# Graph attention over edges, node output layer and routed expert feed-forward

A Trainium2 kernel in raw Bass, and a series of changes to it. Each change is traced through the code, then its result is given.

`build` runs its phases in turn, each in its own `nc.Block()` with one instruction stream per engine and explicit semaphores between them: `prepare_weights`, `node_tables`, `edge_phase` for keys, `segment_softmax`, `edge_phase` for values, `node_output` and `experts`. The edge phases walk 40 groups of four edge tiles in pairs, with two slots `s` for the gathered tables, the edge features and `out`; group `j` is `2 * i + s`. Pool gathers rows by index and scatters results, the Tensor engine multiplies into PSUM, and the Vector and Scalar engines normalise, activate and fill `out`. `Chain` attaches an increment to each Vector instruction passed to it and waits for it before the next one, while DMA semaphores count 16 per transfer. The keys phase writes logits to `dram.logits`, and the values phase accumulates weighted rows into the four tables `dram.sums[t]`, with `out_done[t]` counting the scatters of each tile position in both phases.

## The inputs

The reference program's inputs, by name, type and shape:

~~~text
x: float32 [1250, 512]
src: int32 [20000]
dst: int32 [20000]
edge_attr_128: float32 [20000, 128]
L0_gnn_hk_W1: float32 [640, 512]
L0_gnn_hk_b1: float32 [512]
L0_gnn_hk_g: float32 [512]
L0_gnn_hk_be: float32 [512]
L0_gnn_hk_W2: float32 [512, 512]
L0_gnn_hk_b2: float32 [512]
L0_gnn_hv_W1: float32 [640, 512]
L0_gnn_hv_b1: float32 [512]
L0_gnn_hv_g: float32 [512]
L0_gnn_hv_be: float32 [512]
L0_gnn_hv_W2: float32 [512, 512]
L0_gnn_hv_b2: float32 [512]
L0_gnn_hq_W1: float32 [512, 512]
L0_gnn_hq_b1: float32 [512]
L0_gnn_hq_g: float32 [512]
L0_gnn_hq_be: float32 [512]
L0_gnn_hq_W2: float32 [512, 512]
L0_gnn_hq_b2: float32 [512]
L0_gnn_no_W1: float32 [1024, 512]
L0_gnn_no_b1: float32 [512]
L0_gnn_no_g: float32 [512]
L0_gnn_no_be: float32 [512]
L0_gnn_no_W2: float32 [512, 512]
L0_gnn_no_b2: float32 [512]
L0_ffn_Ws: float32 [512, 8]
L0_ffn_bs: float32 [8]
L0_ffn_W1: float32 [8, 512, 256]
L0_ffn_b1: float32 [8, 256]
L0_ffn_W2: float32 [8, 256, 512]
L0_ffn_b2: float32 [8, 512]
~~~

## The kernel

This version passes the check below. Parts that the changes do not touch are left out, as marked.

~~~python
from contextlib import ExitStack
import concourse.bass as bass
from concourse import mybir
ALU = mybir.AluOpType
ACT = mybir.ActivationFunctionType
AX = mybir.AxisListType
F32 = mybir.dt.float32
I32 = mybir.dt.int32
P = 128
NODES, D = 1250, 512
KC = D // P
NODE_ROWS = 125
NODE_TILES = NODES // NODE_ROWS
EDGES, EF = 20000, 128
EDGE_ROWS = 125
PADS = P - EDGE_ROWS
EDGE_TILES = EDGES // EDGE_ROWS
SUPER = 4
SUPERS = EDGE_TILES // SUPER
PLACES = EDGE_TILES * P
SPAN = PLACES // P
HEADS = 16
HEAD = D // HEADS
HALF = EDGE_TILES // 2
EXPERTS, FF = 8, 256
FC = FF // P
EPS = 1e-5
NEG = -1.0e38
T_P, T_SQ, TABLE_W = D, D + EF, D + EF + 4
Q_W = D + HEADS
L_W = HEADS + 4
SUM_W = D + HEADS
SUM_ROWS = 11 * P
SUM_TABLES = 4
assert NODE_TILES * NODE_ROWS == NODES and EDGE_TILES * EDGE_ROWS == EDGES and SUPERS * SUPER == EDGE_TILES
assert SUM_ROWS >= NODES + P
class Chain:
    def __init__(self, eng, sem, base=0):
        self.eng, self.sem, self.base, self.n = eng, sem, base, 0
    def __call__(self, instruction):
        self.n += 1
        instruction.then_inc(self.sem, 1)
        self.eng.wait_ge(self.sem, self.base + self.n)
class Memory:
    def __init__(self, nc, ctx, prefix):
        self.nc, self.ctx, self.prefix = nc, ctx, prefix
    def sb(self, name, shape, dtype=F32):
        return self.ctx.enter_context(self.nc.sbuf_tensor(f"{self.prefix}_{name}", shape, dtype))
    def ps(self, name, shape=(P, D)):
        return self.ctx.enter_context(self.nc.psum_tensor(f"{self.prefix}_{name}", list(shape), F32))
    def sem(self, name):
        return self.ctx.enter_context(self.nc.semaphore(f"{self.prefix}_{name}"))
def row_bc(vector):
    return vector.partition_broadcast(P)
# ... lines 55 to 57 left out
    link(dve.reciprocal(out, root))
    link(dve.tensor_tensor(tmp, out, out, ALU.mult))
    link(dve.tensor_tensor(tmp, tmp, var, ALU.mult))
    link(dve.tensor_scalar(tmp, tmp, -0.5, 1.5, ALU.mult, ALU.add))
    link(dve.tensor_tensor(out, out, tmp, ALU.mult))
RECIPROCAL_ROOT_LINKS = 5
def wait_here(eng, passed):
    eng.sem_inc(passed, 1)
def prepare_weights(nc, w, keep, dram):
    with ExitStack() as ctx:
        m = Memory(nc, ctx, "prep")
        cT_h = m.sb("cT_h", [P, 2, KC, D])
        cT_e = m.sb("cT_e", [P, 2, KC, EF])
        mean = m.sb("mean", [P, 3, 5])
# ... lines 72 to 79 left out
        same = m.sb("same", [P, 16, P])
        in_rank = m.sb("in_rank", [P, EDGE_TILES])
        flag = m.sb("flag", [P, EDGE_TILES])
        fill = m.sb("fill", [P, EDGE_TILES])
        fill_i = m.sb("fill_i", [P, EDGE_TILES], I32)
        pT = [m.ps(f"pT{i}") for i in range(2)]
        pE = [m.ps(f"pE{i}") for i in range(2)]
# ... lines 87 to 108 left out
        GROUPS = EDGE_TILES // 16
        block = ctx.enter_context(nc.Block())
        @block.sync
        def _(sp):
            for n, (x, tiles) in enumerate(nets):
                sp.dma_start(keep.w1[x][:, :, :], w[f"h{x}_W1"].rearrange("(r p) n -> p r n", p=P)).then_inc(loaded[n], 16)
            sp.dma_start(keep.x[:, :, :], w["x"].rearrange("(t p) n -> p t n", p=NODE_ROWS)).then_inc(keep.x_loaded, 16)
            sp.wait_ge(rows_ready, 2)
            for half in range(2):
                sp.dma_start(dram.dst_rows[half * HALF:(half + 1) * HALF, :], rows[:, half, 1, :]).then_inc(stored, 16)
            sp.wait_ge(stored, 32)
            for g in range(GROUPS):
                if g >= 2:
                    sp.wait_ge(drow_used, g - 1)
                src = dram.dst_rows[16 * g:16 * g + 16, :].rearrange("t p -> (t p)").partition_broadcast(P)
                sp.dma_start(drow[:, g % 2, :, :].rearrange("p t e -> p (t e)"), src).then_inc(drow_in[g % 2], 16)
            sp.wait_ge(zeroed, SUM_TABLES * 16)
        @block.scalar
        def _(act):
# ... lines 128 to 131 left out
            for x, _ in nets:
                act.dma_start(keep.b1[x][:, :], row_bc(w[f"h{x}_b1"])).then_inc(small, 16)
                act.dma_start(keep.be[x][:, :], col(w[f"h{x}_be"]), allow_slow_non_contiguous=True).then_inc(small, 16)
            for n, (x, _) in enumerate(nets[:2]):
                act.dma_start(keep.g[x][:, :], row_bc(w[f"h{x}_g"])).then_inc(small, 16)
                act.dma_start(b_col[:, n, :], col(w[f"h{x}_b1"]), allow_slow_non_contiguous=True).then_inc(small, 16)
            act.dma_start(keep.g_col_q[:, :], col(w["hq_g"]), allow_slow_non_contiguous=True).then_inc(small, 16)
            act.dma_start(keep.b2q[:, :], row_bc(w["hq_b2"])).then_inc(small, 16)
            act.dma_start(keep.b2k[:, :], row_bc(w["hk_b2"])).then_inc(small, 16)
            act.wait_ge(consts, 1)
            for t in range(SUM_TABLES):
# ... lines 143 to 156 left out
        def _(pool):
            pool.memset(zero[:, :], 0.0).then_inc(consts, 1)
            pool.memset(keep.ident[:, :], 0.0).then_inc(pool_own, 1)
            pool.memset(earlier[:, :], 1.0).then_inc(pool_own, 1)
            pool.wait_ge(pool_own, 2)
            pool.affine_select(out=keep.ident[:, :], in_=keep.ident[:, :], compare_op=ALU.not_equal, fill=1.0,
                               base=0, pattern=[[-1, P]], channel_multiplier=1).then_inc(consts, 1)
            pool.affine_select(out=earlier[:, :], in_=earlier[:, :], compare_op=ALU.is_gt, fill=0.0,
                               base=0, pattern=[[-1, P]], channel_multiplier=1).then_inc(consts, 1)
            for half in range(2):
                pool.iota(pad_i[:, half, :], [[1, P]], base=NODES - EDGE_ROWS + PADS * HALF * half,
                          channel_multiplier=PADS).then_inc(consts, 1)
            pool.iota(keep.place_i[:, :], [[PADS, EDGE_TILES]], base=EDGES - EDGE_ROWS, channel_multiplier=1).then_inc(pool_own, 1)
            pool.wait_ge(pool_own, 3)
            pool.iota(keep.place_i[0:EDGE_ROWS, :], [[EDGE_ROWS, EDGE_TILES]], base=0, channel_multiplier=1).then_inc(pool_own, 1)
            pool.iota(fill_i[:, :], [[0, EDGE_TILES]], base=NODES, channel_multiplier=1).then_inc(consts, 1)
        @block.vector
        def _(dve):
            link = Chain(dve, dve_own)
            dve.wait_ge(consts, 6)
            dve.wait_ge(idx_loaded, 64)
            link(dve.memset(rows[:, :, 0, :], 0.0))
            link(dve.tensor_copy(rows[:, :, 1, :], pad_i[:, :, :]))
            for i in range(2):
                dve.tensor_copy(rows[:, :, i, 0:EDGE_ROWS], rows_i[:, :, i, :]).then_inc(rows_ready, 1)
            dve.wait_ge(small, 13 * 16)
            for n, (x, tiles) in enumerate(nets):
                dve.wait_ge(loaded[n], 16)
                w1 = keep.w1[x]
                link(dve.tensor_reduce(mean[:, n, 0:tiles], w1[:, :, :], AX.X, ALU.add))
                link(dve.tensor_scalar(mean[:, n, 0:tiles], mean[:, n, 0:tiles], -1.0 / D, None, ALU.mult))
                for r in range(tiles):
# ... lines 189 to 202 left out
            for g in range(GROUPS):
                dve.wait_ge(drow_in[g % 2], 16 * (g // 2 + 1))
                mine = keep.dst_f[:, 16 * g:16 * g + 16].unsqueeze(2).to_broadcast([P, 16, P])
                mm = dve.tensor_tensor(same[:, :, :], drow[:, g % 2, :, :], mine, ALU.is_equal)
# ... lines 207 to 250 left out
def node_tables(nc, w, keep, dram):
    with ExitStack() as ctx:
        m = Memory(nc, ctx, "node")
        R = NODE_ROWS
# ... lines 255 to 295 left out
        LINKS = 2 * RECIPROCAL_ROOT_LINKS + 11
        block = ctx.enter_context(nc.Block())
        @block.sync
        def _(sp):
            sp.dma_start(w2q[:, :, :], w["hq_W2"].rearrange("(r p) n -> p r n", p=P)).then_inc(w2_loaded, 16)
            with sp.Fori(0, NODE_TILES) as i:
                rows = bass.ds(i * R, R)
                sp.wait_ge(rows_ready, i + 1)
                for n in range(2):
                    sp.dma_start(dram.table[n][rows, :], row[:, n, :]).then_inc(rows_stored, 16)
                sp.wait_ge(q_ready, i + 1)
                sp.dma_start(dram.query[rows, :], q_row[:, :]).then_inc(q_stored, 16)
            sp.wait_ge(rows_stored, NODE_TILES * 32)
            sp.wait_ge(q_stored, NODE_TILES * 16)
        @block.vector
        def _(dve):
            dve.memset(row[:, :, :], 0.0).then_inc(own, 1)
            dve.wait_ge(own, 1)
            dve.wait_ge(keep.x_loaded, 16)
            with dve.Fori(0, NODE_TILES) as i:
                link = Chain(dve, own, i * LINKS + 1)
                x = keep.x[:, bass.ds(i, 1), :].rearrange("p a n -> p (a n)")
                link(dve.bn_stats(stats[:, :], x))
                wait_here(dve, keep.dve_passed)
                link(dve.bn_aggr(mv[:, :], stats[:, :]))
                dve.tensor_scalar(var[:, 0:1], mv[:, 1:2], EPS, None, ALU.add).then_inc(var_ready, 1)
                dve.wait_ge(root_ready, 2 * i + 1)
                reciprocal_root(dve, link, var[:, 0:1], root[:, 0:1], rstd[:, 0:1], tmp[:, 0:1])
                dve.wait_ge(kept, 2 * i)
                dve.tensor_scalar(h[:, :], x, mv[:, 0:1], rstd[:, 0:1], ALU.subtract, ALU.mult).then_inc(h_ready, 1)
# ... lines 326 to 350 left out
        def _(act):
            with act.Fori(0, NODE_TILES) as i:
                act.wait_ge(var_ready, 2 * i + 1)
                act.activation(root[:, 0:1], var[:, 0:1], ACT.Sqrt).then_inc(root_ready, 1)
                act.wait_ge(h_turned, i + 1)
                act.wait_ge(kept, 2 * i)
                act.activation(hT[:, :, :], pH[:, 0:KC * R].rearrange("p (c r) -> p c r", c=KC), ACT.Copy).then_inc(hT_ready, 1)
                for k, n in enumerate((2, 0, 1)):
                    act.wait_ge(first_sb, 3 * i + k + 1)
                    act.activation(square[:, n, :], first[:, n, :], ACT.Square, scale=D ** -0.5,
                                   accum_out=sumsq[:, n:n + 1]).then_inc(squared, 1)
                    if n == 2:
                        act.wait_ge(var_ready, 2 * i + 2)
                        act.activation(root[:, 1:2], var[:, 1:2], ACT.Sqrt).then_inc(root_ready, 1)
                act.wait_ge(q_turned, i + 1)
                for c in range(KC):
                    act.activation(qT[:, c, :], pT[:, c * R:(c + 1) * R], ACT.Relu, bias=keep.be["q"][:, c:c + 1],
                                   scale=keep.g_col_q[:, c:c + 1]).then_inc(qT_ready, 1)
        @block.gpsimd
        def _(pool):
            with pool.Fori(0, NODE_TILES) as i:
                pool.wait_ge(h_ready, i + 1)
                wait_here(pool, keep.pool_passed)
                pool.tensor_copy(keep.h[:, bass.ds(i, 1), :].rearrange("p a n -> p (a n)"), h[:, :]).then_inc(kept, 1)
                pool.wait_ge(hT_ready, i + 1)
                wait_here(pool, keep.pool_passed)
                pool.tensor_copy(keep.hT[:, :, bass.ds(i * R, R)], hT[:, :, :]).then_inc(kept, 1)
        @block.tensor
        def _(pe):
            pe.wait_ge(w2_loaded, 16)
            with pe.Fori(0, NODE_TILES) as i:
                pe.wait_ge(h_ready, i + 1)
                for c in range(KC):
                    mm = pe.transpose(pH[:, c * R:(c + 1) * R], h[:, c * P:(c + 1) * P], keep.ident[0:R, 0:R])
                mm.then_inc(h_turned, 1)
                pe.wait_ge(hT_ready, i + 1)
                pe.wait_ge(own, i * LINKS)
                for n, net in ((2, "q"), (0, "k"), (1, "v")):
                    for c in range(KC):
                        mm = pe.matmul(pF[n][0:R, :], hT[:, c, :], keep.w1[net][:, c, :], start=(c == 0), stop=(c == KC - 1))
                for n in range(2):
                    for c in range(KC):
                        mm = pe.matmul(pP[0:R, n * EF:(n + 1) * EF], hT[:, c, :], keep.w_p[:, n, c, :],
                                       start=(c == 0), stop=(c == KC - 1))
                mm.then_inc(first_done, 1)
                pe.wait_ge(q_normed, i + 1)
                for c in range(KC):
                    mm = pe.transpose(pT[:, c * R:(c + 1) * R], q_norm[:, c * P:(c + 1) * P], keep.ident[0:R, 0:R])
                mm.then_inc(q_turned, 1)
                pe.wait_ge(qT_ready, KC * (i + 1))
                for c in range(KC):
                    mm = pe.matmul(pQ[0:R, :], qT[:, c, :], w2q[:, c, :], start=(c == 0), stop=(c == KC - 1))
                mm.then_inc(q_done, 1)
def edge_phase(nc, w, keep, dram, values):
# ... lines 405 to 407 left out
    with ExitStack() as ctx:
# ... lines 409 to 424 left out
        tmp = m.sb("tmp", [P, SUPER])
        if values:
            drow = [m.sb(f"drow{s}", [P, SUPER, P]) for s in range(2)]
            dcol = [m.sb(f"dcol{s}", [P, SUPER]) for s in range(2)]
# ... lines 429 to 436 left out
        pG = m.ps("pG")
        pH = [m.ps(f"pH{b}") for b in range(2)]
        pL = [m.ps(f"pL{b}") for b in range(2)]
        if values:
            pS = m.ps("pS")
            pD = m.ps("pD")
            drow_in = [m.sem(f"drow_in{s}") for s in range(2)]
            weighted_ready = m.sem("weighted_ready")
            sum_done = m.sem("sum_done")
            sum_copied = m.sem("sum_copied")
        w2_loaded = m.sem("w2_loaded")
        cleared = m.sem("cleared")
        ef_in = [m.sem(f"ef_in{s}") for s in range(2)]
        table_in = [m.sem(f"table_in{s}") for s in range(2)]
        side_in = [m.sem(f"side_in{s}") for s in range(2)]
        pool_own = m.sem("pool_own")
        own = m.sem("dve_own")
        efT_turned = m.sem("efT_turned")
        efT_ready = m.sem("efT_ready")
        gram_done = m.sem("gram_done")
        var_ready = m.sem("var_ready")
        root_ready = m.sem("root_ready")
        diag_ready = m.sem("diag_ready")
        efT_n_turned = m.sem("efT_n_turned")
        efT_n_ready = m.sem("efT_n_ready")
        hid_done = m.sem("hid_done")
        hid_ready = m.sem("hid_ready")
        second_done = m.sem("second_done")
        second_used = m.sem("second_used")
        front_done = m.sem("front_done")
        out_ready = m.sem("out_ready")
        out_done = [m.sem(f"out_done{t}") for t in range(SUPER)]
        PAIRS = SUPERS // 2
        def following(i, s):
            return (i, 1) if s == 0 else (i + 1, 0)
        def rolled(eng, body):
            with eng.Fori(0, PAIRS - 1) as i:
                for s in range(2):
                    body(i, s, following(i, s))
            body(PAIRS - 1, 0, (PAIRS - 1, 1))
            body(PAIRS - 1, 1, None)
        block = ctx.enter_context(nc.Block())
        @block.sync
        def _(sp):
            sp.dma_start(w2[:, :, :], w[f"h{net}_W2"].rearrange("(r p) n -> p r n", p=P)).then_inc(w2_loaded, 16)
            sp.wait_ge(cleared, 2)
            with sp.Fori(0, PAIRS) as i:
                for s in range(2):
                    j = 2 * i + s
                    sp.wait_ge(efT_n_turned, 2 * i)
                    sp.dma_start(ef[s][0:EDGE_ROWS, :, :],
                                 w["edge_attr_128"][bass.ds(j * (SUPER * EDGE_ROWS), SUPER * EDGE_ROWS), :]
                                 .rearrange("(t p) f -> p t f", t=SUPER)).then_inc(ef_in[s], 16)
                    if values:
                        sp.wait_ge(front_done, 2 * i)
                        sp.dma_start(drow[s][:, :, :].rearrange("p t e -> p (t e)"),
                                     dram.dst_rows[bass.ds(j * SUPER, SUPER), :].rearrange("t p -> (t p)").partition_broadcast(P))\
                          .then_inc(drow_in[s], 16)
            for t in range(SUPER):
                sp.wait_ge(out_done[t], 16 * SUPERS)
        @block.gpsimd
        def _(pool):
            for s in range(2):
                pool.memset(ef[s][:, :, :], 0.0).then_inc(cleared, 1)
            def gather(i, s):
                j = 2 * i + s
                cols = bass.ds(j * SUPER, SUPER)
                pool.tensor_copy(src_at[s][:, :], keep.src_i[:, cols]).then_inc(pool_own, 1)
                pool.tensor_copy(side_at[s][:, :], (keep.place_i if values else keep.dst_i)[:, cols]).then_inc(pool_own, 1)
                pool.tensor_copy(out_at[s][:, :], (keep.sum_i if values else keep.place_i)[:, cols]).then_inc(pool_own, 1)
                pool.wait_ge(pool_own, 3 * j + 3)
                wait_here(pool, keep.pool_passed)
                for t in range(SUPER):
                    pool.indirect_dma_start(out=table[s][:, t, :], out_offset=None, in_=dram.table[n_net],
                                            in_offset=bass.IndirectOffsetOnAxis(ap=src_at[s][:, t:t + 1], axis=0))\
                        .then_inc(table_in[s], 16)
                for t in range(SUPER):
                    pool.indirect_dma_start(out=side[s][:, t, :], out_offset=None, in_=dram.expo if values else dram.query,
                                            in_offset=bass.IndirectOffsetOnAxis(ap=side_at[s][:, t:t + 1], axis=0))\
                        .then_inc(side_in[s], 16)
            def body(i, s, nxt):
                j = 2 * i + s
                if nxt:
                    pool.wait_ge(hid_done, KC * j)
                    pool.wait_ge(second_used, SUPER * j)
                    for t in range(SUPER):
                        pool.wait_ge(out_done[t], 16 * j)
                    wait_here(pool, keep.pool_passed)
                    gather(*nxt)
                for t in range(SUPER):
                    pool.wait_ge(out_ready, SUPER * j + t + 1)
                    if values:
                        pool.wait_ge(out_done[t], 16 * j)
                    wait_here(pool, keep.pool_passed)
                    where = bass.IndirectOffsetOnAxis(ap=out_at[s][:, t:t + 1], axis=0)
                    if values:
                        pool.indirect_dma_start(out=dram.sums[t], out_offset=where, in_=out[s][:, t, :], in_offset=None,
                                                compute_op=ALU.add).then_inc(out_done[t], 16)
                    else:
                        pool.indirect_dma_start(out=dram.logits, out_offset=where, in_=out[s][:, t, :],
                                                in_offset=None).then_inc(out_done[t], 16)
            gather(0, 0)
            rolled(pool, body)
        @block.scalar
        def _(act):
# ... lines 542 to 552 left out
            def copy_sum(i, s, t):
                j = 2 * i + s
                act.wait_ge(sum_done, SUPER * j + t + 1)
                act.wait_ge(out_done[t], 32 * i)
                act.activation(out[s][:, t, 0:D], pS[:, :], ACT.Copy).then_inc(sum_copied, 1)
                act.activation(out[s][:, t, D:SUM_W], pD[:, 0:HEADS], ACT.Copy).then_inc(sum_copied, 1)
                act.wait_ge(sum_copied, 2 * (SUPER * j + t + 1))
                act.sem_inc(out_ready, 1)
            def body(i, s, nxt):
                j = 2 * i + s
                for c in range(KC):
                    act.wait_ge(hid_done, KC * j + c + 1)
                    act.activation(hidT[:, c, :], pH[c % 2][:, :], ACT.Relu, bias=keep.be[net][:, c:c + 1])\
                       .then_inc(hid_ready, 1)
                    if c == 1 and nxt:
                        copy_efT(*nxt)
                if nxt:
                    square_root(*nxt)
                if values:
                    copy_sum(i, s, 0)
                    copy_sum(i, s, 1)
                if nxt:
                    copy_efT_n(*nxt)
                if values:
                    copy_sum(i, s, 2)
                    copy_sum(i, s, 3)
# ... lines 579 to 581 left out
            rolled(act, body)
        @block.vector
        def _(dve):
            FRONT = 4 + RECIPROCAL_ROOT_LINKS + (1 if values else 0)
            TILE = 0 if values else 3
            LINKS = FRONT + SUPER * TILE
            def front(i, s, link, others):
                j = 2 * i + s
                dve.wait_ge(gram_done, j + 1)
                dve.wait_ge(table_in[s], 64 * (i + 1))
                dve.wait_ge(ef_in[s], 16 * (i + 1))
                link(dve.tensor_tensor(cross[:, :, :], pG[:, :].rearrange("p (t f) -> p t f", t=SUPER),
                                       table[s][:, :, T_P:T_P + EF], ALU.add))
# ... lines 595 to 603 left out
                for t in range(SUPER):
                    dve.tensor_scalar(diag[:, t, :], keep.ident[:, :], rstd[:, t:t + 1], None, ALU.mult).then_inc(diag_ready, 1)
                if values:
                    link(dve.tensor_copy(dcol[s][:, :], keep.dst_f[:, bass.ds(j * SUPER, SUPER)]))
                    dve.wait_ge(drow_in[s], 16 * (i + 1))
                    for t in range(SUPER):
                        e = dve.tensor_scalar(equal[s][:, t, :], drow[s][:, t, :], dcol[s][:, t:t + 1], None, ALU.is_equal)
                    e.then_inc(front_done, 1)
                else:
                    for t in range(SUPER):
                        dve.wait_ge(out_done[t], 16 * others)
                    dve.tensor_copy(out[s][:, :, HEADS:HEADS + 1].rearrange("p t a -> p (t a)"),
                                    keep.dst_f[:, bass.ds(j * SUPER, SUPER)]).then_inc(front_done, 1)
            def logits(i, s, t, link):
                j = 2 * i + s
                link(dve.tensor_tensor(product[:, :], pL[t % 2][:, :], side[s][:, t, 0:D], ALU.mult))
                dve.sem_inc(second_used, 1)
                link(dve.tensor_reduce(logit[:, :], product[:, :].rearrange("p (h d) -> p h d", h=HEADS), AX.X, ALU.add))
                link(dve.tensor_tensor(out[s][:, t, 0:HEADS], logit[:, :], side[s][:, t, D:Q_W], ALU.add))
                dve.wait_ge(front_done, j + 1)
                dve.sem_inc(out_ready, 1)
            def weigh(i, s, t):
                j = 2 * i + s
                dve.wait_ge(sum_done, SUPER * j + max(t - 1, 0))
                heads = side[s][:, t, :].unsqueeze(2).to_broadcast([P, HEADS, HEAD])
                dve.tensor_tensor(weighted[t % 2][:, 0:D].rearrange("p (h d) -> p h d", h=HEADS),
                                  pL[t % 2][:, :].rearrange("p (h d) -> p h d", h=HEADS), heads, ALU.mult)\
                   .then_inc(second_used, 1)
                dve.tensor_copy(weighted[t % 2][:, D:SUM_W], side[s][:, t, :]).then_inc(weighted_ready, 1)
            def body(i, s, nxt):
                j = 2 * i + s
                link = Chain(dve, own, j * LINKS + FRONT + 1)
                if nxt:
                    front(*nxt, link, j)
                for t in range(SUPER):
                    dve.wait_ge(second_done, SUPER * j + t + 1)
                    if t == 0:
                        dve.wait_ge(side_in[s], 64 * (i + 1))
                    if values:
                        weigh(i, s, t)
                    else:
                        logits(i, s, t, link)
                assert link.n == (LINKS if nxt else LINKS - FRONT)
            if values:
                dve.sem_inc(own, 1)
            else:
                for s in range(2):
                    z = dve.memset(out[s][:, :, :], 0.0)
                z.then_inc(own, 1)
            dve.wait_ge(own, 1)
            front(0, 0, Chain(dve, own, 1), 0)
            rolled(dve, body)
        @block.tensor
        def _(pe):
            def turn_ef(i, s):
                pe.wait_ge(ef_in[s], 16 * (i + 1))
                for t in range(SUPER):
# ... lines 661 to 696 left out
            def add_rows(i, s, t):
                j = 2 * i + s
                if t == 0:
                    pe.wait_ge(front_done, j + 1)
                pe.wait_ge(weighted_ready, SUPER * j + t + 1)
                pe.wait_ge(sum_copied, 2 * (SUPER * j + t))
                pe.matmul(pS[:, :], equal[s][:, t, :], weighted[t % 2][:, 0:D], start=True, stop=True)
                pe.matmul(pD[:, 0:HEADS], equal[s][:, t, :], weighted[t % 2][:, D:SUM_W], start=True, stop=True)\
                  .then_inc(sum_done, 1)
            def body(i, s, nxt):
                for c in range(KC):
                    first_layer(i, s, c)
# ... lines 709 to 759 left out
        def _(sp):
            sp.dma_start(place[:, :, :], dram.logits.rearrange("(p j) f -> p j f", p=P)).then_inc(loaded, 16)
            sp.wait_ge(expo_ready, 1)
            sp.dma_start(dram.expo.rearrange("(p j) f -> p j f", p=P), expo[:, :, :]).then_inc(stored, 16)
            sp.wait_ge(stored, 16)
        @block.scalar
        def _(act):
            act.wait_ge(less, 1)
            act.activation(expo[:, :, :], expo[:, :, :], ACT.Exp, scale=HEAD ** -0.5).then_inc(expo_ready, 1)
# ... lines 769 to 818 left out
        def _(pe):
            pe.wait_ge(ends_ready, 1)
            for k in range(4):
                mm = pe.transpose(pA[0:HEADS, k * P:(k + 1) * P], ends[:, k, :], keep.ident[:, :])
            mm.then_inc(turned, 1)
            pe.wait_ge(carry_ready, 1)
            for k in range(2):
                mm = pe.transpose(pB[:, k * HEADS:(k + 1) * HEADS], carry[:, k, :], keep.ident[0:HEADS, 0:HEADS])
            mm.then_inc(carried, 1)
def node_output(nc, w, keep, dram):
    with ExitStack() as ctx:
        m = Memory(nc, ctx, "outp")
        R = NODE_ROWS
# ... lines 832 to 911 left out
        SETUP = 2 + 2 * KC + 3 + 1
        LINKS = 2 * RECIPROCAL_ROOT_LINKS + 23
        block = ctx.enter_context(nc.Block())
        @block.sync
        def _(sp):
            def load(to, of):
                sp.dma_start(to, of, allow_slow_non_contiguous=True).then_inc(loaded, 16)
            load(w1[:, :, :], w["no_W1"].rearrange("(r p) n -> p r n", p=P))
            load(w2[:, :, :], w["no_W2"].rearrange("(r p) n -> p r n", p=P))
            load(ws[:, :, :], w["Ws"].rearrange("(r p) n -> p r n", p=P))
            load(bs[:, :], row_bc(w["bs"]))
            load(b1[:, :], row_bc(w["no_b1"]))
            load(b2[:, :], row_bc(w["no_b2"]))
            load(b2v[:, :], row_bc(w["hv_b2"]))
            load(g_col[:, :], col(w["no_g"]))
            load(be_col[:, :], col(w["no_be"]))
            load(eb2[:, :], w["b2"])
            with sp.Fori(0, NODE_TILES) as i:
                sp.wait_ge(sums_used, i)
                for t in range(SUM_TABLES):
                    sp.dma_start(sums[:, t, :], dram.sums[t][bass.ds(i * R, R), :]).then_inc(sums_in, 16)
        @block.gpsimd
        def _(pool):
            pool.iota(order_i[:, :], [[-1, EXPERTS]], base=EXPERTS, channel_multiplier=0).then_inc(order_ready, 1)
            with pool.Fori(0, NODE_TILES) as i:
                pool.wait_ge(first_done, i)
                wait_here(pool, keep.pool_passed)
                pool.tensor_copy(hT[:, :, :], keep.hT[:, :, bass.ds(i * R, R)]).then_inc(hT_ready, 1)
                pool.wait_ge(zT_ready, i + 1)
                wait_here(pool, keep.pool_passed)
                pool.tensor_copy(keep.hT[:, :, bass.ds(i * R, R)], zT[:, :, :]).then_inc(zT_kept, 1)
        @block.vector
        def _(dve):
            link = Chain(dve, own)
            dve.wait_ge(order_ready, 1)
            link(dve.tensor_copy(order[:, :], order_i[:, :]))
# ... lines 948 to 955 left out
            assert link.n == SETUP
            dve.sem_inc(ready, 1)
            with dve.Fori(0, NODE_TILES) as i:
                link = Chain(dve, own, i * LINKS + SETUP)
                tile = bass.ds(i, 1)
                x = keep.x[:, tile, :].rearrange("p a n -> p (a n)")
                dve.wait_ge(sums_in, SUM_TABLES * 16 * (i + 1))
# ... lines 963 to 969 left out
                link(dve.tensor_tensor(att[:, :].rearrange("p (h d) -> p h d", h=HEADS),
                                       sums[:, 0, 0:D].rearrange("p (h d) -> p h d", h=HEADS),
                                       den.unsqueeze(2).to_broadcast([R, HEADS, HEAD]), ALU.mult))
                dve.sem_inc(sums_used, 1)
                link(dve.tensor_tensor(bias_v[:, :].rearrange("p (h d) -> p h d", h=HEADS),
                                       b2v[0:R, :].rearrange("p (h d) -> p h d", h=HEADS),
# ... lines 976 to 983 left out
                dve.tensor_scalar(normed[:, :], first[:, :], rstd[:, 0:1], None, ALU.mult).then_inc(normed_ready, 1)
                dve.wait_ge(second_done, i + 1)
                link(dve.tensor_tensor(x1[:, :], pY[0:R, :], b2[0:R, :], ALU.add))
                link(dve.tensor_tensor(x1[:, :], x1[:, :], keep.h[:, tile, :].rearrange("p a n -> p (a n)"), ALU.add))
                link(dve.tensor_tensor(x1[:, :], x1[:, :], x, ALU.add))
                link(dve.bn_stats(stats[:, :], x1[:, :]))
                wait_here(dve, keep.dve_passed)
                link(dve.bn_aggr(mv[:, :], stats[:, :]))
                dve.tensor_scalar(var[:, 1:2], mv[:, 1:2], EPS, None, ALU.add).then_inc(var_ready, 1)
                dve.wait_ge(root_ready, 2 * i + 2)
                reciprocal_root(dve, link, var[:, 1:2], root[:, 1:2], rstd[:, 1:2], tmp[:, 1:2])
                dve.tensor_scalar(z[:, :], x1[:, :], mv[:, 0:1], rstd[:, 1:2], ALU.subtract, ALU.mult).then_inc(z_ready, 1)
                dve.wait_ge(routed, i + 1)
# ... lines 997 to 1005 left out
                link(dve.tensor_scalar(coef[:, :], chosen[:, :], total[:, 0:1], None, ALU.mult))
                dve.sem_inc(coef_ready, 1)
                link(dve.tensor_copy(keep.coef[:, :, tile], coef[:, :].unsqueeze(2)))
                dve.wait_ge(coef_turned, i + 1)
# ... lines 1010 to 1015 left out
        def _(act):
            with act.Fori(0, NODE_TILES) as i:
                act.wait_ge(att_turned, i + 1)
                act.activation(attT[:, :, :], pA[:, 0:KC * R].rearrange("p (c r) -> p c r", c=KC), ACT.Copy)\
                   .then_inc(attT_ready, 1)
                act.wait_ge(first_ready, i + 1)
                act.activation(square[:, :], first[:, :], ACT.Square, scale=D ** -0.5, accum_out=sumsq[:, :])\
                   .then_inc(squared, 1)
                act.wait_ge(var_ready, 2 * i + 1)
                act.activation(root[:, 0:1], var[:, 0:1], ACT.Sqrt).then_inc(root_ready, 1)
                act.wait_ge(norm_turned, i + 1)
                for c in range(KC):
                    act.activation(normT[:, c, :], pN[:, c * R:(c + 1) * R], ACT.Relu, bias=be_col[:, c:c + 1],
                                   scale=g_col[:, c:c + 1]).then_inc(normT_ready, 1)
                act.wait_ge(var_ready, 2 * i + 2)
                act.activation(root[:, 1:2], var[:, 1:2], ACT.Sqrt).then_inc(root_ready, 1)
                act.wait_ge(z_turned, i + 1)
                act.wait_ge(zT_kept, i)
                act.activation(zT[:, :, :], pZ[:, 0:KC * R].rearrange("p (c r) -> p c r", c=KC), ACT.Copy)\
                   .then_inc(zT_ready, 1)
                act.wait_ge(top_ready, i + 1)
                act.activation(expo[:, :], scores[:, :], ACT.Exp, bias=neg_top[:, 0:1], accum_out=total[:, :])\
                   .then_inc(expo_ready, 1)
# ... lines 1039 to 1071 left out
def experts(nc, w, keep, out):
    with ExitStack() as ctx:
        m = Memory(nc, ctx, "ffn")
        R = NODE_ROWS
        GROUPS = [(0, 4), (4, 4), (8, 2)]
# ... lines 1077 to 1090 left out
        NG = len(GROUPS)
        block = ctx.enter_context(nc.Block())
        @block.sync
        def _(sp):
            with sp.Fori(0, EXPERTS // 2) as i:
                for s in range(2):
                    e = bass.ds(2 * i + s, 1)
                    sp.wait_ge(out_done, 2 * i * NODE_TILES)
                    sp.dma_start(w1[s][:, :, :], w["W1"][e, :, :].rearrange("a (r p) n -> p (a r) n", p=P)).then_inc(w_in[s], 16)
                    sp.dma_start(w2[s][:, :, :], w["W2"][e, :, :].rearrange("a (r p) n -> p (a r) n", p=P)).then_inc(w_in[s], 16)
                    sp.dma_start(b1[s][:, :], w["b1"][e, :].rearrange("a (c p) -> p (a c)", p=P),
                                 allow_slow_non_contiguous=True).then_inc(w_in[s], 16)
            sp.wait_ge(added, EXPERTS * NODE_TILES)
            sp.dma_start(out.rearrange("(t p) n -> p t n", p=R), keep.x[:, :, :]).then_inc(stored, 16)
            sp.wait_ge(stored, 16)
        @block.scalar
        def _(act):
            with act.Fori(0, EXPERTS // 2) as i:
                for s in range(2):
                    for g, (t0, n) in enumerate(GROUPS):
                        k = (2 * i + s) * NG + g
                        if g == 2:
                            act.wait_ge(out_done, (2 * i + s) * NODE_TILES + 4)
                        else:
                            act.wait_ge(out_done, (2 * i + s) * NODE_TILES)
                        for f in range(FC):
                            act.wait_ge(hid_done, k * FC + f + 1)
                            act.activation(hid[g % 2][:, f, 0:n * R], pH[f][:, 0:n * R], ACT.Gelu, bias=b1[s][:, f:f + 1])\
                               .then_inc(hid_ready, 1)
        @block.vector
        def _(dve):
            with dve.Fori(0, EXPERTS // 2) as i:
                for s in range(2):
                    e = 2 * i + s
                    dve.tensor_copy(coef[s][:, :].unsqueeze(1), keep.coef[:, bass.ds(e, 1), :]).then_inc(coef_ready, 1)
                    dve.wait_ge(coef_ready, e + 1)
                    dve.wait_ge(added, e * NODE_TILES)
                    for t in range(NODE_TILES):
                        dve.wait_ge(out_done, e * NODE_TILES + t + 1)
                        dve.scalar_tensor_tensor(out=keep.x[:, t, :], in0=pY[t % 3][0:R, :], scalar=coef[s][:, t:t + 1],
                                                 in1=keep.x[:, t, :], op0=ALU.mult, op1=ALU.add).then_inc(added, 1)
        @block.tensor
        def _(pe):
            with pe.Fori(0, EXPERTS // 2) as i:
                for s in range(2):
                    e = 2 * i + s
                    pe.wait_ge(w_in[s], 48 * (i + 1))
                    def hidden(g):
                        t0, n = GROUPS[g]
                        for f in range(FC):
                            pe.wait_ge(hid_ready, (e * NG + g) * FC)
                            for c in range(KC):
                                mm = pe.matmul(pH[f][:, 0:n * R], w1[s][:, c, f * P:(f + 1) * P],
                                               keep.hT[:, c, t0 * R:(t0 + n) * R], start=(c == 0), stop=(c == KC - 1))
                            mm.then_inc(hid_done, 1)
                    def output(g):
                        t0, n = GROUPS[g]
                        pe.wait_ge(hid_ready, (e * NG + g + 1) * FC)
                        for t in range(t0, t0 + n):
                            pe.wait_ge(added, e * NODE_TILES + max(t - 2, 0))
                            for f in range(FC):
                                mm = pe.matmul(pY[t % 3][0:R, :], hid[g % 2][:, f, (t - t0) * R:(t - t0 + 1) * R],
                                               w2[s][:, f, :], start=(f == 0), stop=(f == FC - 1))
                            mm.then_inc(out_done, 1)
                    for g in range(NG):
                        hidden(g)
                        output(g)
class Tables:
    def __init__(self, nc):
        def table(name, shape):
            return nc.dram_tensor(name, shape, F32, kind="Internal").ap()
        self.dst_rows = table("dst_rows", [EDGE_TILES, P])
        self.table = [table(f"first_layer_{x}", [NODES, TABLE_W]) for x in "kv"]
        self.query = table("query", [NODES, Q_W])
        self.logits = table("logits", [PLACES, L_W])
        self.expo = table("expo", [PLACES, HEADS])
        self.sums = [table(f"sums{t}", [SUM_ROWS, SUM_W]) for t in range(SUM_TABLES)]
class Keep:
    def __init__(self, m):
        self.ident = m.sb("ident", [P, P])
        self.x = m.sb("x", [NODE_ROWS, NODE_TILES, D])
        self.h = m.sb("h", [NODE_ROWS, NODE_TILES, D])
        self.hT = m.sb("hT", [P, KC, NODES])
        self.coef = m.sb("coef", [NODE_ROWS, EXPERTS, NODE_TILES])
        self.src_i = m.sb("src_i", [P, EDGE_TILES], I32)
        self.dst_i = m.sb("dst_i", [P, EDGE_TILES], I32)
        self.dst_f = m.sb("dst_f", [P, EDGE_TILES])
        self.sum_i = m.sb("sum_i", [P, EDGE_TILES], I32)
        self.place_i = m.sb("place_i", [P, EDGE_TILES], I32)
        self.w1e = {x: m.sb(f"w1e_{x}", [P, D]) for x in "kv"}
        self.gram = m.sb("gram", [P, 2, EF])
        self.be = {x: m.sb(f"be_{x}", [P, KC]) for x in "kvq"}
        self.x_loaded = m.sem("x_loaded")
        self.pool_passed = m.sem("pool_passed")
        self.dve_passed = m.sem("dve_passed")
    def for_nodes(self, m):
        self.w1 = {x: m.sb(f"w1_{x}", [P, 4 if x == "q" else 5, D]) for x in "kvq"}
        self.b1 = {x: m.sb(f"b1_{x}", [P, D]) for x in "kvq"}
        self.g = {x: m.sb(f"g_{x}", [P, D]) for x in "kv"}
        self.g_col_q = m.sb("g_col_q", [P, KC])
        self.b2q = m.sb("b2q", [P, D])
        self.b2k = m.sb("b2k", [P, D])
        self.w_p = m.sb("w_p", [P, 2, KC, EF])
        self.b_p = m.sb("b_p", [P, 2, EF])
def build(nc, w, out):
    dram = Tables(nc)
    with ExitStack() as ctx:
        keep = Keep(Memory(nc, ctx, "keep"))
        with ExitStack() as early:
            keep.for_nodes(Memory(nc, early, "early"))
            prepare_weights(nc, w, keep, dram)
            node_tables(nc, w, keep, dram)
        edge_phase(nc, w, keep, dram, values=False)
        segment_softmax(nc, keep, dram)
        edge_phase(nc, w, keep, dram, values=True)
        node_output(nc, w, keep, dram)
        experts(nc, w, keep, out)
_GNN = [f"{x}_{y}" for x in ("hk", "hv", "hq", "no") for y in ("W1", "b1", "g", "be", "W2", "b2")]
_FFN = ["Ws", "bs", "W1", "b1", "W2", "b2"]
_NAMES = {"x": "x", "src": "src", "dst": "dst", "edge_attr_128": "edge_attr_128",
          **{f"L0_gnn_{x}": x for x in _GNN}, **{f"L0_ffn_{x}": x for x in _FFN}}
def kernel(**inputs):
# ... lines 1213 to 1218 left out
    for name, short in _NAMES.items():
        a = _np.ascontiguousarray(inputs[name])
        arrays[f"in_{name}"] = a
        w[short] = nc.dram_tensor(f"in_{name}", a.shape, _mybir.dt.from_np(a.dtype), kind="ExternalInput").ap()
    out = nc.dram_tensor("out_0", (NODES, D), _mybir.dt.float32, kind="ExternalOutput").ap()
# ... lines 1224 to 1227 left out
~~~

## The check

Each version is built for the chip and then run in the instruction-level simulator with its race detector on. The run must end, and the outputs must be finite and agree with the reference within bounds. A version can fail by a data race (a PSUM bank conflict among them), a semaphore race, a deadlock, NaN or inf, wrong values, a read of memory that it has not written, or a refusal by the build. The simulator fills memory that was never written with NaN and refuses most reads of bytes that still belong to an earlier tile.

## Change 1, to the kernel above

~~~diff
--- before.py
+++ after.py
@@ -179,7 +179,7 @@
             link(dve.tensor_copy(rows[:, :, 1, :], pad_i[:, :, :]))
             for i in range(2):
                 dve.tensor_copy(rows[:, :, i, 0:EDGE_ROWS], rows_i[:, :, i, :]).then_inc(rows_ready, 1)
-            dve.wait_ge(small, 13 * 16)
+            dve.wait_ge(small, 17 * 16 - 32)
             for n, (x, tiles) in enumerate(nets):
                 dve.wait_ge(loaded[n], 16)
                 w1 = keep.w1[x]
@@ -316,7 +316,6 @@
                 link = Chain(dve, own, i * LINKS + 1)
                 x = keep.x[:, bass.ds(i, 1), :].rearrange("p a n -> p (a n)")
                 link(dve.bn_stats(stats[:, :], x))
-                wait_here(dve, keep.dve_passed)
                 link(dve.bn_aggr(mv[:, :], stats[:, :]))
                 dve.tensor_scalar(var[:, 0:1], mv[:, 1:2], EPS, None, ALU.add).then_inc(var_ready, 1)
                 dve.wait_ge(root_ready, 2 * i + 1)
~~~

The change raises the Vector engine's wait on `small` in `prepare_weights` from 208 to 240, and drops the `wait_here` between `bn_stats` and `bn_aggr` in `node_tables`. Two things are to be checked: whether the DMAs that increment `small` bring it to at least 240, and whether the `link` wait on `own` alone keeps `bn_aggr` from reading `stats` before `bn_stats` has written it.

The printed increments of `small` are DMAs on the Scalar queue. `for x, _ in nets:` issues two for each of k, v and q, which is 6. The loop over `nets[:2]` issues two for each of k and v, which is 4. `keep.g_col_q`, `keep.b2q` and `keep.b2k` add 3. That makes 13 DMAs of 16, or 208, the very product `13 * 16` of the old line. `17 * 16 - 32` is 240, which is 15 DMAs.

The 13 are issued ahead of `act.wait_ge(consts, 1)`, with no wait between them, so `small` comes to rest at 208, short by 32. The Vector engine stays at its wait, ahead of the first `tensor_reduce` over `w1`.

In `node_tables`, `link` gives `bn_stats` an increment of `own` and waits for it before `bn_aggr`; `wait_here` was only `eng.sem_inc(passed, 1)` and held nothing. That place is in order, but its block comes after one that never ends: the Vector engine waits for two DMAs that nobody issues, and the kernel deadlocks.

Verdict: it deadlocks.

Result: the version deadlocked.

~~~text
DeadlockException: Deadlock detected!
simulate(): machine quiescent with 52 timeline(s) still parked — deadlock:
  core 0 I-104: parked on SemWait { wait: SyncWait { sync_type: semaphore, id: 112, ant_name: Some("prep_turned"), wait_mode: sem_ge_imm, wait_value: Some(1), wait_reg: None }, receive_overhead_ns: 8 }
  core 0 I-105: parked on DeviceAcquire { device: Engine { engine: Activation, component: WAIT_STAGE }, role: OTHER, parts: DeviceParts { mask: 65535, mode: 0 } }
  core 0 I-107: parked on DeviceAcquire { device: Engine { engine: Activation, component: WAIT_STAGE }, role: OTHER, parts: DeviceParts { mask: 65535, mode: 0 } }
  core 0 I-108: parked on DeviceAcquire { device: Engine { engine: Activation, component: WAIT_STAGE }, role: OTHER, parts: DeviceParts { mask: 65535, mode: 0 } }
[cut]
~~~

## Change 2, to the kernel above

~~~diff
--- before.py
+++ after.py
@@ -61,8 +61,6 @@
     link(dve.tensor_scalar(tmp, tmp, -0.5, 1.5, ALU.mult, ALU.add))
     link(dve.tensor_tensor(out, out, tmp, ALU.mult))
 RECIPROCAL_ROOT_LINKS = 5
-def wait_here(eng, passed):
-    eng.sem_inc(passed, 1)
 def prepare_weights(nc, w, keep, dram):
     with ExitStack() as ctx:
         m = Memory(nc, ctx, "prep")
@@ -316,7 +314,6 @@
                 link = Chain(dve, own, i * LINKS + 1)
                 x = keep.x[:, bass.ds(i, 1), :].rearrange("p a n -> p (a n)")
                 link(dve.bn_stats(stats[:, :], x))
-                wait_here(dve, keep.dve_passed)
                 link(dve.bn_aggr(mv[:, :], stats[:, :]))
                 dve.tensor_scalar(var[:, 0:1], mv[:, 1:2], EPS, None, ALU.add).then_inc(var_ready, 1)
                 dve.wait_ge(root_ready, 2 * i + 1)
@@ -370,10 +367,8 @@
         def _(pool):
             with pool.Fori(0, NODE_TILES) as i:
                 pool.wait_ge(h_ready, i + 1)
-                wait_here(pool, keep.pool_passed)
                 pool.tensor_copy(keep.h[:, bass.ds(i, 1), :].rearrange("p a n -> p (a n)"), h[:, :]).then_inc(kept, 1)
                 pool.wait_ge(hT_ready, i + 1)
-                wait_here(pool, keep.pool_passed)
                 pool.tensor_copy(keep.hT[:, :, bass.ds(i * R, R)], hT[:, :, :]).then_inc(kept, 1)
         @block.tensor
         def _(pe):
@@ -440,15 +435,12 @@
         if values:
             pS = m.ps("pS")
             pD = m.ps("pD")
-            drow_in = [m.sem(f"drow_in{s}") for s in range(2)]
-            weighted_ready = m.sem("weighted_ready")
-            sum_done = m.sem("sum_done")
-            sum_copied = m.sem("sum_copied")
         w2_loaded = m.sem("w2_loaded")
         cleared = m.sem("cleared")
         ef_in = [m.sem(f"ef_in{s}") for s in range(2)]
         table_in = [m.sem(f"table_in{s}") for s in range(2)]
         side_in = [m.sem(f"side_in{s}") for s in range(2)]
+        drow_in = [m.sem(f"drow_in{s}") for s in range(2)]
         pool_own = m.sem("pool_own")
         own = m.sem("dve_own")
         efT_turned = m.sem("efT_turned")
@@ -464,6 +456,9 @@
         second_done = m.sem("second_done")
         second_used = m.sem("second_used")
         front_done = m.sem("front_done")
+        weighted_ready = m.sem("weighted_ready")
+        sum_done = m.sem("sum_done")
+        sum_copied = m.sem("sum_copied")
         out_ready = m.sem("out_ready")
         out_done = [m.sem(f"out_done{t}") for t in range(SUPER)]
         PAIRS = SUPERS // 2
@@ -505,7 +500,7 @@
                 pool.tensor_copy(side_at[s][:, :], (keep.place_i if values else keep.dst_i)[:, cols]).then_inc(pool_own, 1)
                 pool.tensor_copy(out_at[s][:, :], (keep.sum_i if values else keep.place_i)[:, cols]).then_inc(pool_own, 1)
                 pool.wait_ge(pool_own, 3 * j + 3)
-                wait_here(pool, keep.pool_passed)
+                pool.wait_ge(cleared, 2)
                 for t in range(SUPER):
                     pool.indirect_dma_start(out=table[s][:, t, :], out_offset=None, in_=dram.table[n_net],
                                             in_offset=bass.IndirectOffsetOnAxis(ap=src_at[s][:, t:t + 1], axis=0))\
@@ -521,15 +516,12 @@
                     pool.wait_ge(second_used, SUPER * j)
                     for t in range(SUPER):
                         pool.wait_ge(out_done[t], 16 * j)
-                    wait_here(pool, keep.pool_passed)
                     gather(*nxt)
                 for t in range(SUPER):
                     pool.wait_ge(out_ready, SUPER * j + t + 1)
+                    where = bass.IndirectOffsetOnAxis(ap=out_at[s][:, t:t + 1], axis=0)
                     if values:
                         pool.wait_ge(out_done[t], 16 * j)
-                    wait_here(pool, keep.pool_passed)
-                    where = bass.IndirectOffsetOnAxis(ap=out_at[s][:, t:t + 1], axis=0)
-                    if values:
                         pool.indirect_dma_start(out=dram.sums[t], out_offset=where, in_=out[s][:, t, :], in_offset=None,
                                                 compute_op=ALU.add).then_inc(out_done[t], 16)
                     else:
@@ -935,10 +927,8 @@
             pool.iota(order_i[:, :], [[-1, EXPERTS]], base=EXPERTS, channel_multiplier=0).then_inc(order_ready, 1)
             with pool.Fori(0, NODE_TILES) as i:
                 pool.wait_ge(first_done, i)
-                wait_here(pool, keep.pool_passed)
                 pool.tensor_copy(hT[:, :, :], keep.hT[:, :, bass.ds(i * R, R)]).then_inc(hT_ready, 1)
                 pool.wait_ge(zT_ready, i + 1)
-                wait_here(pool, keep.pool_passed)
                 pool.tensor_copy(keep.hT[:, :, bass.ds(i * R, R)], zT[:, :, :]).then_inc(zT_kept, 1)
         @block.vector
         def _(dve):
@@ -987,7 +977,6 @@
                 link(dve.tensor_tensor(x1[:, :], x1[:, :], keep.h[:, tile, :].rearrange("p a n -> p (a n)"), ALU.add))
                 link(dve.tensor_tensor(x1[:, :], x1[:, :], x, ALU.add))
                 link(dve.bn_stats(stats[:, :], x1[:, :]))
-                wait_here(dve, keep.dve_passed)
                 link(dve.bn_aggr(mv[:, :], stats[:, :]))
                 dve.tensor_scalar(var[:, 1:2], mv[:, 1:2], EPS, None, ALU.add).then_inc(var_ready, 1)
                 dve.wait_ge(root_ready, 2 * i + 2)
@@ -1181,8 +1170,6 @@
         self.gram = m.sb("gram", [P, 2, EF])
         self.be = {x: m.sb(f"be_{x}", [P, KC]) for x in "kvq"}
         self.x_loaded = m.sem("x_loaded")
-        self.pool_passed = m.sem("pool_passed")
-        self.dve_passed = m.sem("dve_passed")
     def for_nodes(self, m):
         self.w1 = {x: m.sb(f"w1_{x}", [P, 4 if x == "q" else 5, D]) for x in "kvq"}
         self.b1 = {x: m.sb(f"b1_{x}", [P, D]) for x in "kvq"}
~~~

The change deletes `wait_here` and its two semaphores, adds a wait on `cleared` in `gather`, and allocates five `edge_phase` semaphores in both phases. Two things are to be checked: whether the remaining waits hold each Pool and Vector instruction that followed a `wait_here` until its operands are ready, and whether the semaphores of each phase fit the supply and start at zero.

`wait_here` is `eng.sem_inc(passed, 1)`, an increment without a wait, and all nine printed calls go. Pool's copies in `node_tables` stand behind `h_ready` and `hT_ready`, each raised by the instruction that writes the source; those in `node_output` stand behind `first_done` and `zT_ready`. `link` waits on `own` between `bn_stats` and `bn_aggr`, a semaphore wait of the kind that the Trainium skill ("VectorE: DVE Perf Modes") says makes such a same-engine read-after-write safe. Each `gather` makes three index copies and waits for `pool_own` at `3 * j + 3`; `cleared` gets its 2 from Pool's own memsets, issued before `gather(0, 0)`. Scatters keep `out_ready` and, with `values`, `out_done[t]`; `where` only describes an operand.

The printed list in `edge_phase` was 28 semaphores for keys and 33 for values; now both ask for 33, held by the phase's `ExitStack`. `Keep` holds one where it held three, so 34 of the printed ones are live, of the 256 on the core, of which some are reserved. For keys the five extra ones stay untouched, because their users run under `if values` or write `pS`, made only then. For values the names and the allocating call are the same, and the kernel above passes with both edge phases counting from zero on semaphores from that call.

Verdict: it passes the check.

Result: the version passed the check.

## Change 3, on top of change 2

~~~diff
--- before.py
+++ after.py
@@ -500,7 +500,6 @@
                 pool.tensor_copy(side_at[s][:, :], (keep.place_i if values else keep.dst_i)[:, cols]).then_inc(pool_own, 1)
                 pool.tensor_copy(out_at[s][:, :], (keep.sum_i if values else keep.place_i)[:, cols]).then_inc(pool_own, 1)
                 pool.wait_ge(pool_own, 3 * j + 3)
-                pool.wait_ge(cleared, 2)
                 for t in range(SUPER):
                     pool.indirect_dma_start(out=table[s][:, t, :], out_offset=None, in_=dram.table[n_net],
                                             in_offset=bass.IndirectOffsetOnAxis(ap=src_at[s][:, t:t + 1], axis=0))\
@@ -577,7 +576,7 @@
             FRONT = 4 + RECIPROCAL_ROOT_LINKS + (1 if values else 0)
             TILE = 0 if values else 3
             LINKS = FRONT + SUPER * TILE
-            def front(i, s, link, others):
+            def front(i, s, link):
                 j = 2 * i + s
                 dve.wait_ge(gram_done, j + 1)
                 dve.wait_ge(table_in[s], 64 * (i + 1))
@@ -602,8 +601,10 @@
                         e = dve.tensor_scalar(equal[s][:, t, :], drow[s][:, t, :], dcol[s][:, t:t + 1], None, ALU.is_equal)
                     e.then_inc(front_done, 1)
                 else:
-                    for t in range(SUPER):
-                        dve.wait_ge(out_done[t], 16 * others)
+                    dve.wait_ge(out_done[0], 32 * i)
+                    dve.wait_ge(out_done[1], 32 * i)
+                    dve.wait_ge(out_done[2], 32 * i)
+                    dve.wait_ge(out_done[3], 32 * i)
                     dve.tensor_copy(out[s][:, :, HEADS:HEADS + 1].rearrange("p t a -> p (t a)"),
                                     keep.dst_f[:, bass.ds(j * SUPER, SUPER)]).then_inc(front_done, 1)
             def logits(i, s, t, link):
@@ -626,7 +627,7 @@
                 j = 2 * i + s
                 link = Chain(dve, own, j * LINKS + FRONT + 1)
                 if nxt:
-                    front(*nxt, link, j)
+                    front(*nxt, link)
                 for t in range(SUPER):
                     dve.wait_ge(second_done, SUPER * j + t + 1)
                     if t == 0:
@@ -643,7 +644,7 @@
                     z = dve.memset(out[s][:, :, :], 0.0)
                 z.then_inc(own, 1)
             dve.wait_ge(own, 1)
-            front(0, 0, Chain(dve, own, 1), 0)
+            front(0, 0, Chain(dve, own, 1))
             rolled(dve, body)
         @block.tensor
         def _(pe):
~~~

The change drops the `cleared` wait from `gather` and replaces the `16 * others` threshold of `front` on `out_done` with `32 * i`, written out for four semaphores. Two things are to be checked: whether the gathers need no ordering after the memsets of `ef`, and whether every scatter counted in `32 * i` can finish before `front` returns, with `out[s]` free by then.

`gather` writes `table[s]` and `side[s]` and reads its indices from `src_at[s]` and `side_at[s]`, which the wait on `pool_own` at `3 * j + 3` covers. The memsets that raise `cleared` fill `ef[s]`; the DMA into `ef[s]` is on the Sync queue, behind its own `sp.wait_ge(cleared, 2)`. The gathers need no order after the memsets, so the first place is in order.

In the keys phase `front(0, 0)` and `front(0, 1)` wait for `32 * 0` and pass. `logits` of group 0 raises `out_ready` to 4, Pool scatters four tiles, and each `out_done[t]` becomes 16.

Next, `body(0, 1, (1, 0))` on the Vector engine calls `front(1, 0)` ahead of its own `logits`. It waits for `out_done[0]` at 32, which includes the scatter of group 1. Pool holds that scatter until `out_ready` reaches `SUPER * 1 + 0 + 1`, or 5, and the fifth increment belongs to `logits` of group 1, behind the waiting `front`. Slot 0 of `out` was free already at 16, yet the Vector engine and Pool now wait for each other: a deadlock.

Verdict: it deadlocks.

Result: the version deadlocked.

~~~text
DeadlockException: Deadlock detected!
simulate(): machine quiescent with 22 timeline(s) still parked — deadlock:
  Core 0: DVE waits for PL, PL waits for DVE.
  The program has branches, so an instruction said to be still to come may never run.
  Core 0: DVE is stuck at I-1412 (EventSemaphore, just before kernel.py:608): edge_k_out_done0 (Sem170) is 16 and must be >= 32. PL I-891 (DMACopy, kernel.py:527) adds 16 on each pass of its loop, and PL is stuck in that loop at I-968; 3 more instructions would add to it.
  Core 0: PL is stuck at I-968 (RegisterMove, just before kernel.py:527): edge_k_out_ready (Sem169) is 4 and must be >= 5. DVE I-1293 (EventSemaphore, just before kernel.py:612) adds 1 on each pass of its loop, and DVE is stuck in that loop at I-1412; 15 more instructions would add to it.
[cut]
~~~
